# A change to a kernel

A Trainium2 kernel in raw Bass. Each change is traced through the code before it is run; then its result is given, and at the end why.

## The inputs

From the reference program:

~~~python
kernel_name = 'mk_audio_tower_d1_tok_audfeat512_r4_32d3b5'
~~~

The reference program's inputs, by name, type and shape:

~~~text
x: float32 [128, 256, 128]
L0_tok_W: float32 [1, 128]
L0_tok_b: float32 [1]
L0_attn_W_Q: float32 [128, 128]
L0_attn_W_K: float32 [128, 128]
L0_attn_W_V: float32 [128, 128]
L0_attn_W_G: float32 [128, 128]
L0_attn_W_O: float32 [128, 128]
L0_attn_gn_weight: float32 [128]
L0_attn_gn_bias: float32 [128]
L0_ffn_Wg: float32 [128, 8]
L0_ffn_W1: float32 [8, 128, 512]
L0_ffn_b1: float32 [8, 512]
L0_ffn_W2: float32 [8, 512, 128]
L0_ffn_b2: float32 [8, 128]
L0_ffn_ln_g: float32 [128]
L0_ffn_ln_b: float32 [128]
L0_ffn_out_g: float32 [128]
L0_ffn_out_b: float32 [128]
~~~

## The kernel

This version passes the check below. Parts that the changes do not touch are left out, as marked.

~~~python
from contextlib import ExitStack
import numpy as np
import concourse.bass as bass
from concourse import mybir
ALU = mybir.AluOpType
ACT = mybir.ActivationFunctionType
F32 = mybir.dt.float32
BF16 = mybir.dt.bfloat16
U32 = mybir.dt.uint32
AX_X = mybir.AxisListType.X
P = 128
B, S, D = 128, 256, 128
BLOCK, TOPK = 128, 16
ROWS = B * S // BLOCK
HALVES = ROWS // P
T = S // BLOCK * TOPK
TILES = B * T // P
GT = 4
GN = GT * P
G = TILES // GT
HEADS, DH = 8, 16
E, HID = 8, 512
HC = HID // P
EPS = 1e-5
# ... lines 25 to 31 stand in the diff
C_ROW16 = C_ROW8 + 8
C_BASE = C_ROW16 + 16
C_IOTA = C_BASE + 1
C_HALF = C_IOTA + E
C_ALL = C_HALF + 4
def constants():
    c = np.zeros((P, C_ALL), np.float32)
    p = np.arange(P)
# ... lines 40 to 53 left out
ds = bass.ds
SMALL = 14
def program(nc, x, tok_w, tok_b, wq, wk, wv, wg, wo, gn_w, gn_b, ffn_wg, w1, b1, w2, b2,
# ... lines 57 to 60 left out
    with ExitStack() as ctx:
        def sb(name, shape, dt=F32):
            return ctx.enter_context(nc.sbuf_tensor(name, shape, dt))
        def ps(name, shape):
            return ctx.enter_context(nc.psum_tensor(name, shape, F32))
        def sem(name):
            return ctx.enter_context(nc.semaphore(name))
        cst = sb("cst", [P, C_ALL])
        decay = cst[:, C_MASK:C_MASK + HEADS * P].rearrange("p (j n) -> p j n", j=4)
        ident = cst[:, C_ID:C_ID + P]
        tokw = sb("tokw", [P, D])
        tokb = sb("tokb", [P, 1])
        wq_s, wk_s, wo_s = sb("wq_s", [P, D]), sb("wk_s", [P, D]), sb("wo_s", [P, D])
        wvg = sb("wvg", [P, 2, D])
        vmean = sb("vmean", [P, HEADS])
        gnw, gnb = sb("gnw", [P, D]), sb("gnb", [P, D])
        outg, outb = sb("outg", [P, D]), sb("outb", [P, D])
        lng, lnb = sb("lng", [P, 1]), sb("lnb", [P, 1])
        wgate = sb("wgate", [P, E])
        w1_s = sb("w1_s", [P, E, HID])
        w2_s = sb("w2_s", [P, E, HC, D])
# ... lines 82 to 89 stand in the diff
        bestf = sb("bestf", [P, TOPK])
        spread = sb("spread", [P, 8, TOPK])
        index = sb("index", [P, TILES], U32)
        hsel = sb("hsel", [P, TILES, D])
        stats = sb("stats", [P, 2, GT, 6])
# ... lines 95 to 106 stand in the diff
        gvar2 = sb("gvar2", [P, GT * HEADS])
        grstd = sb("grstd", [P, GT * HEADS])
        halves = sb("halves", [P, GT * HEADS])
        gate = sb("gate", [P, GT, D])
        normed = sb("normed", [P, GT, D])
        normw = sb("normw", [P, GT, D])
        pre = sb("pre", [P, GT, D])
        th = sb("th", [P, GT, D])
        act_s = sb("act_s", [P, GT, D])
        actT = sb("actT", [P, GN])
        var2, rstd2 = sb("var2", [P, GT]), sb("rstd2", [P, GT])
        var3, rstd3 = sb("var3", [P, GT]), sb("rstd3", [P, GT])
        var4, rstd4 = sb("var4", [P, GT]), sb("rstd4", [P, GT])
        xnTg = sb("xnTg", [P, GN])
        topg, topig = sb("topg", [P, GT, 8]), sb("topig", [P, GT, 8], U32)
        hn2 = sb("hn2", [P, TILES, D])
        xhat = sb("xhat", [P, GT, D])
        xnT = sb("xnT", [P, G, GN])
        logit = sb("logit", [P, GT, E])
        top12 = sb("top12", [P, TILES, 2])
        topif = sb("topif", [P, TILES, 2])
# ... lines 128 to 133 left out
        hid = xring[:, :, :].rearrange("p a b -> p (a b)")[:, 0:2 * HC * GN].rearrange("p (a c n) -> p a c n", a=2, c=HC)
        b2hi, b2mid, b2lo = sb("b2hi", [1, E, D], BF16), sb("b2mid", [1, E, D], BF16), sb("b2lo", [1, E, D], BF16)
        b2rest, b2rest2, b2_s = (hn2[0:1, n * E:(n + 1) * E, :] for n in range(3))
        b2_parts = sb("b2_parts", [3, E, D], BF16)
        ones3 = sb("ones3", [3, P], BF16)
        acc, y, yw = ln, act_s, xhat
        yo = sb("yo", [P, 2, GT, D])
        meanvar3 = sb("meanvar3", [P, GT, 2])
# ... lines 142 to 149 stand in the diff
        s_top = sem("s_top")
# ... lines 151 to 170 stand in the diff
        s_up, s_hid, s_down, s_acc = sem("s_up"), sem("s_hid"), sem("s_down"), sem("s_acc")
# ... lines 172 to 193 stand in the diff
            sp.dma_start(tokb[:, :], tok_b.partition_broadcast(P)).then_inc(s_x0, 16)
# ... lines 195 to 205 stand in the diff
                sp.dma_start(w1_s[:, e, :], w1[e]).then_inc(s_wbig, 16)
                sp.dma_start(w2_s[:, e, :, :], w2[e].rearrange("(c p) d -> p c d", p=P)).then_inc(s_wbig, 16)
            with sp.Fori(0, G // 2) as i:
                for odd in range(2):
                    g = i * 2 + odd
                    sp.wait_ge(s_fin, (g + 1) * (GT + 3))
                    sp.dma_start(out_groups[g], yo[:, odd, :, :]).then_inc(s_out[odd], 16)
            for odd in range(2):
# ... lines 214 to 255 stand in the diff
        @block.scalar
        def _(act):
            small = [(wq_s[:, :], wq), (wk_s[:, :], wk), (wo_s[:, :], wo), (wvg[:, 0, :], wv), (wvg[:, 1, :], wg), (wgate[:, :], ffn_wg),
                     (gnw[:, :], gn_w.partition_broadcast(P)), (gnb[:, :], gn_b.partition_broadcast(P)),
                     (outg[:, :], out_g.partition_broadcast(P)), (outb[:, :], out_b.partition_broadcast(P)),
                     (lng[:, :], ln_g.unsqueeze(1)), (lnb[:, :], ln_b.unsqueeze(1)),
                     (b1_rows[:, :], b1.rearrange("e (c p) -> (e c) p", p=P)), (b2_s[:, :, :], b2.unsqueeze(0))]
# ... lines 263 to 295 stand in the diff
            with act.Fori(0, G) as g:
                for e in range(E):
                    for c in range(HC):
                        n = e * HC + c
                        act.wait_ge(s_up, g * (E * HC) + n + 1)
                        if n >= 2 * HC and c == 0:
                            act.wait_ge(s_down, g * E + e - 1)
                        nc.scalar.activation(hid[:, e % 2, c, :], bank[n % 4][:, :], ACT.Gelu_apprx_tanh,
                                             bias=b1_s[:, n:n + 1]).then_inc(s_hid, 1)
        @block.vector
# ... lines 306 to 351 stand in the diff
                                              ALU.add, ALU.add))
                nc.vector.tensor_tensor(spread[:, :, :], bestf[:, :].unsqueeze(1).to_broadcast([P, 8, TOPK]),
# ... lines 354 to 360 stand in the diff
                dve.drain()
# ... lines 362 to 424 stand in the diff
            dve.wait_ge(s_rt, 2)
            nc.vector.reciprocal(conf12[:, :, 0], esum[:, :]).then_inc(s_rt, 1)
            dve.wait_ge(s_rt, 3)
            nc.vector.tensor_tensor(conf12[:, :, 1], conf12[:, :, 0], e2[:, :], ALU.mult).then_inc(s_rt, 1)
            iota = cst[:, C_IOTA:C_IOTA + E].unsqueeze(1).to_broadcast([P, TILES, E])
            for k, pick in enumerate((pick1, pick2)):
                nc.vector.tensor_tensor(pick[:, :, :], iota, topif[:, :, k:k + 1].to_broadcast([P, TILES, E]),
                                        ALU.is_equal).then_inc(s_rt, 1)
            dve.wait_ge(s_rt, 6)
            for k, pick in enumerate((pick1, pick2)):
                nc.vector.tensor_tensor(pick[:, :, :], pick[:, :, :], conf12[:, :, k:k + 1].to_broadcast([P, TILES, E]),
                                        ALU.mult).then_inc(s_rt, 1)
# ... lines 437 to 442 left out
            with dve.Fori(0, G // 2) as i:
                for odd in range(2):
# ... lines 445 to 459 left out
                    for j in range(GT):
                        nc.vector.tensor_scalar(y[:, j, :], acc[:, j, :], meanvar3[:, j, 0:1], rstd4[:, j:j + 1],
                                                ALU.subtract, ALU.mult).then_inc(s_fin, 1)
                    dve.wait_ge(s_fin, g * (GT + 3) + GT)
                    nc.vector.tensor_tensor(yw[:, :, :], y[:, :, :], outg[:, :].unsqueeze(1).to_broadcast([P, GT, D]),
                                            ALU.mult).then_inc(s_fin, 1)
                    dve.wait_ge(s_fin, g * (GT + 3) + GT + 1)
                    nc.vector.tensor_tensor(y[:, :, :], yw[:, :, :], outb[:, :].unsqueeze(1).to_broadcast([P, GT, D]),
                                            ALU.add).then_inc(s_fin, 1)
                    dve.wait_ge(s_fin, g * (GT + 3) + GT + 2)
                    dve.wait_ge(s_out[odd], i * 16 + 1)
                    nc.vector.tensor_tensor(yo[:, odd, :, :], y[:, :, :], hsel[:, ds(g * GT, GT), :],
                                            ALU.add).then_inc(s_fin, 1)
        @block.tensor
# ... lines 474 to 540 stand in the diff
            with pe.Fori(0, G) as g:
                def up(e):
                    for c in range(HC):
                        n = e * HC + c
                        if n >= 4:
                            pe.wait_ge(s_hid, g * (E * HC) + n - 3)
                        pe.matmul(bank[n % 4][:, :], w1_s[:, e, c * P:(c + 1) * P],
                                  xnT[:, ds(g, 1), :].rearrange("p a n -> p (a n)"), start=True, stop=True).then_inc(s_up, 1)
                def lower(e):
                    pe.wait_ge(s_hid, g * (E * HC) + (e + 1) * HC)
                    pe.wait_ge(s_acc, g * (E * GT) + max(e - 1, 0) * GT + 1)
                    for j in range(GT):
                        dst = down[e % 2][:, j * D:(j + 1) * D]
                        pe.matmul(dst, ones3[:, :], b2_parts[:, e, :], start=True, stop=False)
                        for c in range(HC):
                            last = pe.matmul(dst, hid[:, e % 2, c, j * P:(j + 1) * P], w2_s[:, e, c, :],
# ... lines 557 to 577 left out
~~~

## The check

Each version is built for the chip and then run in the instruction-level simulator with its race detector on. The run must end, and the outputs must be finite and agree with the reference within bounds. A version can fail by a data race, a semaphore race, a deadlock, NaN or inf, wrong values, a read of memory that it has not written, or a refusal by the build. The simulator fills memory that was never written with NaN and refuses most reads of bytes that still belong to an earlier tile. The race detector takes semaphore waits and drains, with what follows from them, as order. Queue order serves between TensorE's matmuls and transposes, except in the row-tile case below; on another engine it does not order a compute instruction's write after an earlier compute instruction's read, whatever the distance. It also counts as data races, when nothing orders them, two engines on one PSUM bank and 32-partition quadrant, reads included; two matmuls from different row tiles of one tiling mode into one bank and quadrant; and two Pool instructions in which different Q7 cores both read or both write the same 16 partitions, the cores being counted from each operand's start partition. A wait on an engine's compute instruction covers its earlier compute instructions. Most reads of SBUF or PSUM bytes last written under another tensor's name are refused, padding included.

## Change 1, to the kernel above

~~~diff
--- before.py
+++ after.py
@@ -25,7 +25,7 @@
 LOWEST = -3.4028234663852886e38
 CH = 16
 NCH = BLOCK // CH
-RING = 4
+RING = 5
 C_MASK, C_ID = 0, HEADS * P
 C_PAR = C_ID + P
 C_ROW8 = C_PAR + 2
@@ -82,8 +82,7 @@
         b1_s = sb("b1_s", [P, E * HC])
         b1_rows = sb("b1_rows", [E * HC, P])
         xring = sb("xring", [P, RING, CH * D])
-        product = sb("product", [P, D])
-        score = sb("score", [P, BLOCK])
+        score = sb("score", [P, HALVES, BLOCK])
         score2 = sb("score2", [P, BLOCK])
         best = sb("best", [P, TOPK])
         besti = sb("besti", [P, TOPK], U32)
@@ -95,12 +94,15 @@
         meanvar = sb("meanvar", [P, GT, 2])
         meanvar2 = sb("meanvar2", [P, GT, 2])
         var1 = sb("var1", [P, GT])
-        rstd1 = sb("rstd1", [P, GT])
+        rstd1, nm1 = sb("rstd1", [P, GT]), sb("nm1", [P, GT])
+        nm2, nm3 = sb("nm2", [P, GT]), sb("nm3", [P, GT])
         ln = sb("ln", [P, GT, D])
         lnT = sb("lnT", [P, GN])
-        qeo = sb("qeo", [P, 2, GT, 2, P])
-        kT = sb("kT", [P, 2, GN])
-        vg = sb("vg", [P, 2, GT, 2, D])
+        qeo = sb("qeo", [P, GT, 2, P])
+        kT = sb("kT", [P, GN])
+        vpad = sb("vpad", [P, GT, 2, D])
+        gts = sb("gts", [P, GT, D])
+        retT = sb("retT", [P, GT, P])
         prob = sb("prob", [P, GT, HEADS, P])
         square = sb("square", [P, GN])
         gvar = sb("gvar", [P, GT * HEADS])
@@ -142,8 +144,7 @@
         stats3 = sb("stats3", [P, GT, 6])
         bank = [ps(f"bank{i}", [P, 512]) for i in range(4)]
         pscore = ps("pscore", [P, 4, 2, 2 * P])
-        ps_t1, ps_a, ps_b, ps_o = bank
-        ps_t2, ps_wo, ps_t3, ps_r = (pscore[:, i].rearrange("p a b -> p (a b)") for i in range(4))
+        ps_ret, ps_a, ps_b, ps_c = bank
         s_cst, s_x0, s_w = sem("s_cst"), sem("s_tokw"), sem("s_weights")
         s_x = [sem(f"s_xchunk{i}") for i in range(RING)]
         s_score = sem("s_score")
@@ -151,20 +152,19 @@
         s_spread = sem("s_spread")
         s_idxps = sem("s_idxps")
         s_index = sem("s_index")
-        s_gather = [sem("s_gather0"), sem("s_gather1")]
-        s_prep, s_v = sem("s_prep"), sem("s_v")
+        s_gather = [sem(f"s_gather{g}") for g in range(G)]
+        s_prep = sem("s_prep")
         s_b1t, s_b1 = sem("s_b1t"), sem("s_b1")
-        s_stat1, s_rs1, s_ln = sem("s_stat1"), sem("s_rs1"), sem("s_ln")
-        s_pow = sem("s_pow")
-        s_t1, s_lnT = sem("s_t1"), sem("s_lnT")
-        s_q, s_k, s_vg = sem("s_q"), sem("s_k"), sem("s_vg")
-        s_qc, s_kc, s_vgc = sem("s_qc"), sem("s_kc"), sem("s_vgc")
-        s_sc, s_prob, s_o = sem("s_sc"), sem("s_prob"), sem("s_o")
+        s_scoreA, s_prod, s_zero = sem("s_scoreA"), sem("s_prod"), sem("s_zero")
+        s_stat1, s_rs1, s_nm1, s_ln = sem("s_stat1"), sem("s_rs1"), sem("s_nm1"), sem("s_ln")
+        s_t1, s_lnT, s_q, s_k, s_v, s_g = (sem(n) for n in ("s_t1", "s_lnT", "s_q", "s_k", "s_v", "s_g"))
+        s_qc, s_kc, s_vc, s_gc = (sem(n) for n in ("s_qc", "s_kc", "s_vc", "s_gc"))
+        s_sc, s_prob, s_ret, s_retc, s_tret = (sem(n) for n in ("s_sc", "s_prob", "s_ret", "s_retc", "s_tret"))
         s_sq, s_gvar, s_grs = sem("s_sq"), sem("s_gvar"), sem("s_grs")
         s_gate, s_norm, s_normw, s_pre = sem("s_gate"), sem("s_norm"), sem("s_normw"), sem("s_pre")
-        s_th, s_act, s_t2, s_actT = sem("s_th"), sem("s_act"), sem("s_t2"), sem("s_actT")
-        s_wo, s_h2, s_stat2, s_rs2, s_xhat = sem("s_wo"), sem("s_h2"), sem("s_stat2"), sem("s_rs2"), sem("s_xhat")
-        s_t3, s_xnT, s_r, s_logit = sem("s_t3"), sem("s_xnT"), sem("s_r"), sem("s_logit")
+        s_th, s_act, s_tz, s_zT, s_wo = (sem(n) for n in ("s_th", "s_act", "s_tz", "s_zT", "s_wo"))
+        s_stat2, s_rs2, s_nm2, s_xhat, s_hn2 = (sem(n) for n in ("s_stat2", "s_rs2", "s_nm2", "s_xhat", "s_hn2"))
+        s_t3, s_xnT, s_r, s_logit, s_tc = (sem(n) for n in ("s_t3", "s_xnT", "s_r", "s_logit", "s_tc"))
         s_rt = sem("s_router")
         s_e2 = sem("s_e2")
         s_conft, s_confT = sem("s_conft"), sem("s_confT")
@@ -172,22 +172,29 @@
         s_b2 = sem("s_b2")
         s_y, s_stat3, s_rs3, s_fin = sem("s_y"), sem("s_stat3"), sem("s_rs3"), sem("s_fin")
         s_out = [sem("s_out0"), sem("s_out1")]
-        s_half, s_pf, s_ps, s_p3, s_xnTc = sem("s_half"), sem("s_pf"), sem("s_ps"), sem("s_p3"), sem("s_xnTc")
-        s_df, s_ds, s_d3, s_hn2 = sem("s_df"), sem("s_ds"), sem("s_d3"), sem("s_hn2")
-        s_mx, s_mi, s_tc, s_parts = sem("s_mx"), sem("s_mi"), sem("s_tc"), sem("s_parts")
+        s_half, s_w0, s_parts = sem("s_half"), sem("s_w0"), sem("s_parts")
         s_wbig = sem("s_wbig")
         down = [pscore[:, i].rearrange("p a b -> p (a b)") for i in range(2)]
         block = ctx.enter_context(nc.Block())
-        def mix_schedule(eng, first, second):
-            first(0, 0)
-            first(1, 1)
-            second(0, 0)
-            with eng.Fori(0, (G - 2) // 2) as i:
-                for odd in range(2):
-                    g = i * 2 + (1 + odd)
-                    first(g + 1, odd)
-                    second(g, 1 - odd)
-            second(G - 1, (G - 1) % 2)
+        def chunks_of(half, owner):
+            return [half * NCH + k for k in range(NCH) if (k % 3 == 2 or k == 0) == bool(owner)]
+        def here(p):
+            return not isinstance(p, int) or 0 <= p < G
+        def mix_schedule(eng, step):
+            for i in range(-2, 3):
+                step(i)
+            with eng.Fori(3, G - 2) as i:
+                step(i)
+            for i in range(G - 2, G + 3):
+                step(i)
+        def used_up(eng, c):
+            for owner, s_used in enumerate((s_score, s_scoreA)):
+                mine = [n for h in range(HALVES) for n in chunks_of(h, owner)]
+                if c in mine:
+                    eng.wait_ge(s_used, mine.index(c) + 1)
+        def scored(eng, half):
+            for owner, s_used in enumerate((s_score, s_scoreA)):
+                eng.wait_ge(s_used, sum(len(chunks_of(h, owner)) for h in range(half + 1)))
         @block.sync
         def _(sp):
             sp.dma_start(tokw[:, :], tok_w[0].partition_broadcast(P)).then_inc(s_x0, 16)
@@ -195,11 +202,11 @@
             for c in range(HALVES * NCH):
                 half, k = c // NCH, c % NCH
                 if c >= RING:
-                    sp.wait_ge(s_score, c - RING + 1)
+                    used_up(sp, c - RING)
                 sp.dma_start(xring[:, c % RING, :], x_chunks[half * P:(half + 1) * P, k, :]).then_inc(s_x[c % RING], 16)
                 if c == 3:
                     sp.dma_start(cst[:, :], consts).then_inc(s_cst, 16)
-            sp.wait_ge(s_v, 6)
+            sp.wait_ge(s_w0, 6)
             for n, part in enumerate((b2hi, b2mid, b2lo)):
                 sp.dma_start(b2_parts[n:n + 1, :, :], part[:, :, :]).then_inc(s_parts, 16)
             for e in range(E):
@@ -214,42 +221,54 @@
                 sp.wait_ge(s_out[odd], 16 * (G // 2) + 1)
         @block.gpsimd
         def _(pool):
+            nc.gpsimd.memset(vpad[:, :, :, :], 0.0).then_inc(s_zero, 1)
             nc.gpsimd.memset(halves[:, :], -0.5).then_inc(s_half, 1)
             pool.wait_ge(s_half, 1)
             def power(dst, base):
                 return nc.gpsimd.tensor_tensor(dst, base, halves[:, 0:base.shape[1]], ALU.pow)
+            def products(half):
+                for c in chunks_of(half, 1):
+                    pool.wait_ge(s_x[c % RING], 16 * (c // RING + 1))
+                    rows = xring[:, c % RING, :].rearrange("p (t d) -> p t d", d=D)
+                    nc.gpsimd.tensor_tensor(rows, rows, tokw[:, :].unsqueeze(1).to_broadcast([P, CH, D]),
+                                            ALU.mult).then_inc(s_prod, 1)
             def gather(g):
-                if g % (G // HALVES) == 0:
-                    pool.wait_ge(s_index, g // (G // HALVES) + 1)
-                if g >= 2:
-                    pool.wait_ge(s_gather[g % 2], 16 * GT * (g // 2))
                 for t in range(g * GT, (g + 1) * GT):
                     nc.gpsimd.indirect_dma_start(
                         out=hsel[:, t, :], out_offset=None, in_=x_tokens,
-                        in_offset=bass.IndirectOffsetOnAxis(ap=index[:, t:t + 1], axis=0)).then_inc(s_gather[g % 2], 16)
-            def first(g, par):
-                pool.wait_ge(s_stat1, g + 1)
-                power(rstd1[:, :], var1[:, :]).then_inc(s_rs1, 1)
-            def second(g, par):
-                pool.wait_ge(s_vgc, g * 2 + 2)
-                nc.gpsimd.tensor_tensor(gate[:, :, :], vg[:, par, :, 1, :],
-                                        gnb[:, :].unsqueeze(1).to_broadcast([P, GT, D]), ALU.add).then_inc(s_gate, 1)
-                pool.wait_ge(s_gvar, g + 1)
-                power(grstd[:, :], gvar2[:, :]).then_inc(s_grs, 1)
-                pool.wait_ge(s_norm, g + 1)
-                nc.gpsimd.tensor_tensor(normw[:, :, :], normed[:, :, :],
-                                        gnw[:, :].unsqueeze(1).to_broadcast([P, GT, D]), ALU.mult).then_inc(s_normw, 1)
-                pool.wait_ge(s_normw, g + 1)
-                pool.wait_ge(s_gate, g + 1)
-                nc.gpsimd.tensor_tensor(pre[:, :, :], normw[:, :, :], gate[:, :, :], ALU.add).then_inc(s_pre, 1)
-                pool.wait_ge(s_stat2, g * 2 + 2)
-                power(rstd2[:, :], var2[:, :]).then_inc(s_rs2, 1)
-                power(rstd3[:, :], var3[:, :]).then_inc(s_rs2, 1)
-                pool.wait_ge(s_xnT, g + 1)
-                nc.gpsimd.tensor_copy(xnT[:, ds(g, 1), :], xnTg[:, :].unsqueeze(1)).then_inc(s_xnTc, 1)
-            for g in range(G):
+                        in_offset=bass.IndirectOffsetOnAxis(ap=index[:, t:t + 1], axis=0)).then_inc(s_gather[g], 16)
+            def step(i):
+                if here(i - 1):
+                    pool.wait_ge(s_gc, i)
+                    nc.gpsimd.tensor_tensor(gate[:, :, :], gts[:, :, :],
+                                            gnb[:, :].unsqueeze(1).to_broadcast([P, GT, D]), ALU.add).then_inc(s_gate, 1)
+                if isinstance(i, int) and i == 2:
+                    pool.wait_ge(s_index, 2)
+                    for g in range(G // 2, G):
+                        gather(g)
+                if here(i - 2):
+                    pool.wait_ge(s_stat2, (i - 2) * 2 + 2)
+                    power(rstd2[:, :], var2[:, :]).then_inc(s_rs2, 1)
+                    power(rstd3[:, :], var3[:, :]).then_inc(s_rs2, 1)
+                if here(i - 1):
+                    pool.wait_ge(s_gvar, i)
+                    power(grstd[:, :], gvar2[:, :]).then_inc(s_grs, 1)
+                    pool.wait_ge(s_norm, i)
+                    nc.gpsimd.tensor_tensor(normw[:, :, :], normed[:, :, :],
+                                            gnw[:, :].unsqueeze(1).to_broadcast([P, GT, D]), ALU.mult).then_inc(s_normw, 1)
+                    pool.wait_ge(s_normw, i)
+                    pool.wait_ge(s_gate, i)
+                    nc.gpsimd.tensor_tensor(pre[:, :, :], normw[:, :, :], gate[:, :, :], ALU.add).then_inc(s_pre, 1)
+                if here(i + 2):
+                    pool.wait_ge(s_stat1, i + 3)
+                    power(rstd1[:, :], var1[:, :]).then_inc(s_rs1, 1)
+            pool.wait_ge(s_x0, 32)
+            products(0)
+            pool.wait_ge(s_index, 1)
+            for g in range(G // 2):
                 gather(g)
-            mix_schedule(pool, first, second)
+            products(1)
+            mix_schedule(pool, step)
             with pool.Fori(0, G) as g:
                 pool.wait_ge(s_stat3, g + 1)
                 power(rstd4[:, :], var4[:, :]).then_inc(s_rs3, 1)
@@ -263,33 +282,81 @@
             assert len(small) == SMALL
             for dst, src in small:
                 act.dma_start(dst, src).then_inc(s_w, 16)
-            def first(g, par):
-                act.wait_ge(s_t1, g + 1)
-                nc.scalar.activation(lnT[:, :], ps_t1[:, :], ACT.Copy).then_inc(s_lnT, 1)
-                act.wait_ge(s_q, g + 1)
-                for odd in range(2):
-                    nc.scalar.activation(qeo[:, par, :, odd, :], ps_a[:, :].rearrange("p (t n) -> p t n", t=GT), ACT.Copy,
-                                         scale=cst[:, C_PAR + odd:C_PAR + odd + 1]).then_inc(s_qc, 1)
-                act.wait_ge(s_k, g + 1)
-                nc.scalar.activation(kT[:, par, :], ps_b[:, :], ACT.Copy).then_inc(s_kc, 1)
-                for r, bank_ in enumerate((ps_a, ps_b)):
-                    act.wait_ge(s_vg, g * 2 + r + 1)
-                    nc.scalar.activation(vg[:, par, 2 * r:2 * r + 2, :, :].rearrange("p a b n -> p (a b n)"),
-                                         bank_[:, :], ACT.Copy).then_inc(s_vgc, 1)
-            def second(g, par):
-                act.wait_ge(s_o, g + 1)
-                nc.scalar.activation(square[:, :], ps_o[:, :], ACT.Square).then_inc(s_sq, 1)
-                act.wait_ge(s_pre, g + 1)
-                nc.scalar.activation(th[:, :, :], pre[:, :, :], ACT.Tanh, scale=0.5).then_inc(s_th, 1)
-                act.wait_ge(s_t2, g + 1)
-                nc.scalar.activation(actT[:, :], ps_t2, ACT.Copy).then_inc(s_actT, 1)
-                act.wait_ge(s_t3, g + 1)
-                if not (isinstance(g, int) and g == 0):
-                    act.wait_ge(s_xnTc, g + 0)
-                nc.scalar.activation(xnTg[:, :], ps_t3, ACT.Identity, scale=lng[:, 0:1], bias=lnb[:, 0:1]).then_inc(s_xnT, 1)
+            def hsel_g(g, j):
+                return hsel[:, ds(g * GT + j, 1), :].rearrange("p a d -> p (a d)")
+            def sums(half):
+                for c in chunks_of(half, 1):
+                    act.wait_ge(s_prod, [n for h in range(HALVES) for n in chunks_of(h, 1)].index(c) + 1)
+                    for t in range(CH):
+                        row = xring[:, c % RING, t * D:(t + 1) * D]
+                        n = c % NCH * CH + t
+                        last = nc.scalar.activation(row, row, ACT.Copy, accum_out=score[:, half, n:n + 1])
+                    last.then_inc(s_scoreA, 1)
+            def step(i):
+                if here(i - 2):
+                    act.wait_ge(s_tz, i - 1)
+                    nc.scalar.activation(actT[:, :], ps_b[:, :], ACT.Copy).then_inc(s_zT, 1)
+                if here(i - 1):
+                    act.wait_ge(s_ret, i)
+                    nc.scalar.activation(retT[:, :, :].rearrange("p a b -> p (a b)"), ps_ret[:, :], ACT.Copy).then_inc(s_retc, 1)
+                if here(i):
+                    act.wait_ge(s_v, i + 1)
+                    heads = ps_a[:, :].rearrange("p (t h e d) -> p t h e d", t=GT, e=2, d=DH)
+                    if isinstance(i, int) and i == 0:
+                        act.wait_ge(s_zero, 1)
+                    for odd in range(2):
+                        nc.scalar.activation(vpad[:, :, odd, :].rearrange("p t (h e d) -> p t h e d", e=2, d=DH)[:, :, :, odd, :],
+                                             heads[:, :, :, odd, :], ACT.Copy).then_inc(s_vc, 1)
+                    act.wait_ge(s_g, i + 1)
+                    if here(i - 1):
+                        act.wait_ge(s_gate, i)
+                    nc.scalar.activation(gts[:, :, :].rearrange("p a b -> p (a b)"), ps_b[:, :], ACT.Copy).then_inc(s_gc, 1)
+                if here(i - 1):
+                    act.wait_ge(s_tret, i)
+                    if here(i - 2):
+                        act.wait_ge(s_gvar, i - 1)
+                    nc.scalar.activation(square[:, :], ps_a[:, :], ACT.Square).then_inc(s_sq, 1)
+                if here(i + 1):
+                    act.wait_ge(s_t1, i + 2)
+                    nc.scalar.activation(lnT[:, :], ps_b[:, :], ACT.Copy).then_inc(s_lnT, 1)
+                if here(i - 2):
+                    act.wait_ge(s_nm2, (i - 2) * 2 + 2)
+                    if here(i - 3):
+                        act.wait_ge(s_t3, i - 2)
+                    for j in range(GT):
+                        last = nc.scalar.activation(xhat[:, j, :], hsel_g(i - 2, j), ACT.Identity,
+                                                    scale=rstd3[:, j:j + 1], bias=nm3[:, j:j + 1])
+                    last.then_inc(s_xhat, 1)
+                    for j in range(GT):
+                        nc.scalar.activation(hn2[:, ds((i - 2) * GT + j, 1), :].rearrange("p a d -> p (a d)"), hsel_g(i - 2, j),
+                                             ACT.Identity, scale=rstd2[:, j:j + 1], bias=nm2[:, j:j + 1]).then_inc(s_hn2, 1)
+                    act.wait_ge(s_t3, i - 1)
+                    nc.scalar.activation(xnTg[:, :], ps_c[:, :], ACT.Identity, scale=lng[:, 0:1], bias=lnb[:, 0:1])
+                    nc.scalar.activation(xnT[:, ds(i - 2, 1), :].rearrange("p a n -> p (a n)"), ps_c[:, :], ACT.Identity,
+                                         scale=lng[:, 0:1], bias=lnb[:, 0:1]).then_inc(s_xnT, 1)
+                if here(i + 1):
+                    act.wait_ge(s_k, i + 2)
+                    nc.scalar.activation(kT[:, :], ps_b[:, :], ACT.Copy).then_inc(s_kc, 1)
+                    act.wait_ge(s_q, i + 2)
+                    for odd in range(2):
+                        nc.scalar.activation(qeo[:, :, odd, :], ps_c[:, :].rearrange("p (t n) -> p t n", t=GT), ACT.Copy,
+                                             scale=cst[:, C_PAR + odd:C_PAR + odd + 1]).then_inc(s_qc, 1)
+                if here(i - 1):
+                    act.wait_ge(s_pre, i)
+                    nc.scalar.activation(th[:, :, :], pre[:, :, :], ACT.Tanh, scale=0.5).then_inc(s_th, 1)
+                if here(i + 2):
+                    act.wait_ge(s_nm1, i + 3)
+                    if here(i + 1):
+                        act.wait_ge(s_t1, i + 2)
+                    for j in range(GT):
+                        last = nc.scalar.activation(ln[:, j, :], hsel_g(i + 2, j), ACT.Identity,
+                                                    scale=rstd1[:, j:j + 1], bias=nm1[:, j:j + 1])
+                    last.then_inc(s_ln, 1)
             act.wait_ge(s_cst, 16)
             act.wait_ge(s_w, 16 * SMALL)
-            mix_schedule(act, first, second)
+            sums(0)
+            sums(1)
+            mix_schedule(act, step)
             act.wait_ge(s_rt, 1)
             nc.scalar.activation(e2[:, :], gap[:, :], ACT.Exp).then_inc(s_e2, 1)
             act.wait_ge(s_b1, 1)
@@ -306,46 +373,49 @@
         def _(dve):
             dve.wait_ge(s_w, 16 * SMALL)
             wv_heads = wvg[:, 0, :].rearrange("p (h d) -> p h d", h=HEADS)
-            nc.vector.tensor_reduce(vmean[:, :], wv_heads, AX_X, ALU.add).then_inc(s_v, 1)
-            dve.wait_ge(s_v, 1)
+            nc.vector.tensor_reduce(vmean[:, :], wv_heads, AX_X, ALU.add).then_inc(s_w0, 1)
+            dve.wait_ge(s_w0, 1)
             nc.vector.scalar_tensor_tensor(out=wv_heads, in0=vmean[:, :].unsqueeze(2).to_broadcast([P, HEADS, DH]),
                                            scalar=-1.0 / DH, in1=wv_heads, op0=ALU.mult, op1=ALU.add).then_inc(s_prep, 1)
             nc.vector.tensor_scalar(wo_s[:, :], wo_s[:, :], 0.5, None, ALU.mult).then_inc(s_prep, 1)
-            nc.vector.tensor_copy(b2hi[:, :, :], b2_s[:, :, :]).then_inc(s_v, 1)
-            dve.wait_ge(s_v, 2)
-            nc.vector.tensor_tensor(b2rest[:, :, :], b2_s[:, :, :], b2hi[:, :, :], ALU.subtract).then_inc(s_v, 1)
-            dve.wait_ge(s_v, 3)
-            nc.vector.tensor_copy(b2mid[:, :, :], b2rest[:, :, :]).then_inc(s_v, 1)
-            dve.wait_ge(s_v, 4)
-            nc.vector.tensor_tensor(b2rest2[:, :, :], b2rest[:, :, :], b2mid[:, :, :], ALU.subtract).then_inc(s_v, 1)
-            dve.wait_ge(s_v, 5)
-            nc.vector.tensor_copy(b2lo[:, :, :], b2rest2[:, :, :]).then_inc(s_v, 1)
+            nc.vector.tensor_copy(b2hi[:, :, :], b2_s[:, :, :]).then_inc(s_w0, 1)
+            dve.wait_ge(s_w0, 2)
+            nc.vector.tensor_tensor(b2rest[:, :, :], b2_s[:, :, :], b2hi[:, :, :], ALU.subtract).then_inc(s_w0, 1)
+            dve.wait_ge(s_w0, 3)
+            nc.vector.tensor_copy(b2mid[:, :, :], b2rest[:, :, :]).then_inc(s_w0, 1)
+            dve.wait_ge(s_w0, 4)
+            nc.vector.tensor_tensor(b2rest2[:, :, :], b2rest[:, :, :], b2mid[:, :, :], ALU.subtract).then_inc(s_w0, 1)
+            dve.wait_ge(s_w0, 5)
+            nc.vector.tensor_copy(b2lo[:, :, :], b2rest2[:, :, :]).then_inc(s_w0, 1)
             nc.vector.memset(ones3[:, :], 1.0).then_inc(s_prep, 1)
             dve.wait_ge(s_b1t, 1)
-            nc.vector.tensor_copy(b1_s[:, :], ps_t1[:, 0:E * HC]).then_inc(s_b1, 1)
+            nc.vector.tensor_copy(b1_s[:, :], ps_a[:, 0:E * HC]).then_inc(s_b1, 1)
             dve.wait_ge(s_x0, 32)
             dve.wait_ge(s_cst, 16)
-            step = 0
-            for half in range(HALVES):
-                for k in range(NCH):
-                    c = half * NCH + k
+            steps = 0
+            def chain(instruction):
+                nonlocal steps
+                steps += 1
+                instruction.then_inc(s_top, 1)
+                dve.wait_ge(s_top, steps)
+            def scores(chunks):
+                for c in chunks:
+                    half = c // NCH
                     dve.wait_ge(s_x[c % RING], 16 * (c // RING + 1))
                     for t in range(CH):
-                        n = k * CH + t
+                        n = c % NCH * CH + t
+                        row = xring[:, c % RING, t * D:(t + 1) * D]
                         last = nc.vector.tensor_tensor_reduce(
-                            out=xring[:, c % RING, t * D:(t + 1) * D], in0=xring[:, c % RING, t * D:(t + 1) * D], in1=tokw[:, :],
-                            scale=1.0, scalar=0.0, op0=ALU.mult, op1=ALU.add, accum_out=score[:, n:n + 1])
+                            out=row, in0=row, in1=tokw[:, :],
+                            scale=1.0, scalar=0.0, op0=ALU.mult, op1=ALU.add, accum_out=score[:, half, n:n + 1])
                     last.then_inc(s_score, 1)
-                def chain(instruction):
-                    nonlocal step
-                    step += 1
-                    instruction.then_inc(s_top, 1)
-                    dve.wait_ge(s_top, step)
-                dve.wait_ge(s_score, (half + 1) * NCH)
-                chain(nc.vector.tensor_scalar(score[:, :], score[:, :], tokb[:, 0:1], None, ALU.add))
-                chain(nc.vector.max(best[:, 0:8], score[:, :]))
-                chain(nc.vector.max_index(besti[:, 0:8], best[:, 0:8], score[:, :]))
-                chain(nc.vector.match_replace(score2[:, :], best[:, 0:8], score[:, :], LOWEST))
+            def select(half):
+                scored(dve, half)
+                sc = score[:, half, :]
+                chain(nc.vector.tensor_scalar(sc, sc, tokb[:, 0:1], None, ALU.add))
+                chain(nc.vector.max(best[:, 0:8], sc))
+                chain(nc.vector.max_index(besti[:, 0:8], best[:, 0:8], sc))
+                chain(nc.vector.match_replace(score2[:, :], best[:, 0:8], sc, LOWEST))
                 chain(nc.vector.max(best[:, 8:16], score2[:, :]))
                 chain(nc.vector.max_index(besti[:, 8:16], best[:, 8:16], score2[:, :]))
                 chain(nc.vector.tensor_scalar(bestf[:, :], besti[:, :], cst[:, C_BASE:C_BASE + 1], float(half * P * BLOCK),
@@ -354,7 +424,7 @@
                                         cst[:, C_ROW8:C_ROW8 + 8].unsqueeze(2).to_broadcast([P, 8, TOPK]),
                                         ALU.mult).then_inc(s_spread, 1)
                 dve.wait_ge(s_idxps, half + 1)
-                nc.vector.tensor_copy(index[:, half * 16:half * 16 + 16], ps_t1[:, 0:16]).then_inc(s_index, 1)
+                nc.vector.tensor_copy(index[:, half * 16:half * 16 + 16], ps_c[:, 0:16]).then_inc(s_index, 1)
             def statistics(stats_, meanvar_, rows):
                 for j in range(GT):
                     nc.vector.bn_stats(stats_[:, j, :], rows[j])
@@ -362,63 +432,82 @@
                 for j in range(GT):
                     nc.vector.bn_aggr(meanvar_[:, j, :], stats_[:, j, :])
                 dve.drain()
-            def first(g, par):
-                dve.wait_ge(s_gather[par], (g - par + 2) * (8 * GT))
-                rows = [hsel[:, ds(g * GT + j, 1), :].rearrange("p a d -> p (a d)") for j in range(GT)]
-                statistics(stats[:, 0], meanvar, rows)
-                nc.vector.tensor_scalar(var1[:, :], meanvar[:, :, 1], EPS, None, ALU.add).then_inc(s_stat1, 1)
-                dve.wait_ge(s_rs1, g + 1)
-                if not (isinstance(g, int) and g == 0):
-                    dve.wait_ge(s_t1, g + 0)
-                for j in range(GT):
-                    nc.vector.tensor_scalar(ln[:, j, :], rows[j], meanvar[:, j, 0:1], rstd1[:, j:j + 1],
-                                            ALU.subtract, ALU.mult).then_inc(s_ln, 1)
-            def second(g, par):
-                for t in range(GT):
-                    dve.wait_ge(s_sc, g * GT + t // 2 * 2 + 2)
+            def hsel_g(g, j):
+                return hsel[:, ds(g * GT + j, 1), :].rearrange("p a d -> p (a d)")
+            def minus_mean(dst, meanvar_, rstd):
+                return nc.vector.scalar_tensor_tensor(out=dst, in0=meanvar_[:, :, 0], scalar=-1.0, in1=rstd,
+                                                      op0=ALU.mult, op1=ALU.mult)
+            def probs(g, r):
+                dve.wait_ge(s_sc, g * 2 + r + 1)
+                for t in (2 * r, 2 * r + 1):
                     nc.vector.tensor_tensor(prob[:, t, :, :].rearrange("p (j i) n -> p j (i n)", i=2), pscore[:, :, t % 2, :],
                                             decay, ALU.mult).then_inc(s_prob, 1)
-                dve.wait_ge(s_sq, g + 1)
-                nc.vector.tensor_reduce(gvar[:, :], square[:, :].rearrange("p (a d) -> p a d", d=DH), AX_X, ALU.add)
-                dve.drain()
-                nc.vector.tensor_scalar(gvar2[:, :], gvar[:, :], 1.0 / DH, EPS, ALU.mult, ALU.add).then_inc(s_gvar, 1)
-                dve.wait_ge(s_grs, g + 1)
-                nc.vector.tensor_tensor(normed[:, :, :].rearrange("p t (h d) -> p (t h) d", d=DH),
-                                        ps_o[:, :].rearrange("p (a d) -> p a d", d=DH),
-                                        grstd[:, :].unsqueeze(2).to_broadcast([P, GT * HEADS, DH]), ALU.mult).then_inc(s_norm, 1)
-                dve.wait_ge(s_th, g + 1)
-                nc.vector.scalar_tensor_tensor(out=act_s[:, :, :], in0=th[:, :, :], scalar=1.0, in1=pre[:, :, :],
-                                               op0=ALU.add, op1=ALU.mult).then_inc(s_act, 1)
-                dve.wait_ge(s_wo, g + 1)
-                tiles = hsel[:, ds(g * GT, GT), :]
-                nc.vector.tensor_tensor(tiles, ps_wo.rearrange("p (t d) -> p t d", t=GT), tiles, ALU.add).then_inc(s_h2, 1)
-                dve.drain()
-                rows = [hsel[:, ds(g * GT + j, 1), :].rearrange("p a d -> p (a d)") for j in range(GT)]
-                statistics(stats[:, 1], meanvar2, rows)
-                nc.vector.tensor_scalar(var2[:, :], meanvar2[:, :, 1], EPS, None, ALU.add).then_inc(s_stat2, 1)
-                nc.vector.tensor_scalar(var3[:, :], meanvar2[:, :, 1], 1.0 + EPS, EPS * EPS,
-                                        ALU.mult, ALU.add).then_inc(s_stat2, 1)
-                dve.wait_ge(s_rs2, g * 2 + 2)
-                for j in range(GT):
-                    nc.vector.tensor_scalar(xhat[:, j, :], rows[j], meanvar2[:, j, 0:1], rstd3[:, j:j + 1],
-                                            ALU.subtract, ALU.mult).then_inc(s_xhat, 1)
-                for j in range(GT):
-                    nc.vector.tensor_scalar(hn2[:, ds(g * GT + j, 1), :].rearrange("p a d -> p (a d)"), rows[j],
-                                            meanvar2[:, j, 0:1], rstd2[:, j:j + 1],
-                                            ALU.subtract, ALU.mult).then_inc(s_hn2, 1)
-                dve.wait_ge(s_r, g + 1)
-                nc.vector.tensor_copy(logit[:, :, :], ps_r[:, 0:GT * E].rearrange("p (t e) -> p t e", e=E)).then_inc(s_logit, 1)
-                dve.drain()
-                for j in range(GT):
-                    nc.vector.max(topg[:, j, :], logit[:, j, :])
-                dve.drain()
-                for j in range(GT):
-                    nc.vector.max_index(topig[:, j, :], topg[:, j, :], logit[:, j, :]).then_inc(s_mi, 1)
-                nc.vector.tensor_copy(top12[:, ds(g * GT, GT), :], topg[:, :, 0:2]).then_inc(s_tc, 1)
-                dve.wait_ge(s_mi, (g + 1) * GT)
-                nc.vector.tensor_copy(topif[:, ds(g * GT, GT), :], topig[:, :, 0:2]).then_inc(s_tc, 1)
-            mix_schedule(dve, first, second)
-            dve.wait_ge(s_tc, 2 * G)
+            def step(i):
+                if here(i):
+                    probs(i, 0)
+                if here(i - 3):
+                    dve.wait_ge(s_r, i - 2)
+                    nc.vector.tensor_copy(logit[:, :, :], ps_a[:, 0:GT * E].rearrange("p (t e) -> p t e", e=E)).then_inc(s_logit, 1)
+                    dve.drain()
+                    for j in range(GT):
+                        nc.vector.max(topg[:, j, :], logit[:, j, :])
+                    dve.drain()
+                    for j in range(GT):
+                        nc.vector.max_index(topig[:, j, :], topg[:, j, :], logit[:, j, :])
+                    nc.vector.tensor_copy(top12[:, ds((i - 3) * GT, GT), :], topg[:, :, 0:2])
+                    dve.drain()
+                    nc.vector.tensor_copy(topif[:, ds((i - 3) * GT, GT), :], topig[:, :, 0:2]).then_inc(s_tc, 1)
+                if isinstance(i, int) and i in (0, 1):
+                    mine = chunks_of(1, 0)
+                    scores(mine[:3] if i == 0 else mine[3:])
+                    if i == 1:
+                        select(1)
+                if here(i - 2):
+                    dve.wait_ge(s_wo, i - 1)
+                    tiles = hsel[:, ds((i - 2) * GT, GT), :]
+                    nc.vector.tensor_tensor(tiles, ps_c[:, :].rearrange("p (t d) -> p t d", t=GT), tiles, ALU.add)
+                    dve.drain()
+                    statistics(stats[:, 1], meanvar2, [hsel_g(i - 2, j) for j in range(GT)])
+                    nc.vector.tensor_scalar(var2[:, :], meanvar2[:, :, 1], EPS, None, ALU.add).then_inc(s_stat2, 1)
+                    nc.vector.tensor_scalar(var3[:, :], meanvar2[:, :, 1], 1.0 + EPS, EPS * EPS,
+                                            ALU.mult, ALU.add).then_inc(s_stat2, 1)
+                if here(i - 1):
+                    dve.wait_ge(s_sq, i)
+                    nc.vector.tensor_reduce(gvar[:, :], square[:, :].rearrange("p (a d) -> p a d", d=DH), AX_X, ALU.add)
+                    dve.drain()
+                    nc.vector.tensor_scalar(gvar2[:, :], gvar[:, :], 1.0 / DH, EPS, ALU.mult, ALU.add).then_inc(s_gvar, 1)
+                if here(i - 2):
+                    dve.wait_ge(s_rs2, (i - 2) * 2 + 2)
+                    if here(i - 3):
+                        dve.wait_ge(s_hn2, (i - 2) * GT)
+                    minus_mean(nm2[:, :], meanvar2, rstd2[:, :]).then_inc(s_nm2, 1)
+                    minus_mean(nm3[:, :], meanvar2, rstd3[:, :]).then_inc(s_nm2, 1)
+                if here(i):
+                    probs(i, 1)
+                if here(i - 1):
+                    dve.wait_ge(s_grs, i)
+                    nc.vector.tensor_tensor(normed[:, :, :].rearrange("p t (h d) -> p (t h) d", d=DH),
+                                            ps_a[:, :].rearrange("p (a d) -> p a d", d=DH),
+                                            grstd[:, :].unsqueeze(2).to_broadcast([P, GT * HEADS, DH]), ALU.mult).then_inc(s_norm, 1)
+                if here(i + 2):
+                    if isinstance(i, int):
+                        dve.wait_ge(s_gather[i + 2], 16 * GT)
+                    else:
+                        dve.wait_ge(s_gather[G - 1], 16 * GT)
+                    statistics(stats[:, 0], meanvar, [hsel_g(i + 2, j) for j in range(GT)])
+                    nc.vector.tensor_scalar(var1[:, :], meanvar[:, :, 1], EPS, None, ALU.add).then_inc(s_stat1, 1)
+                    dve.wait_ge(s_rs1, i + 3)
+                    if here(i + 1):
+                        dve.wait_ge(s_ln, i + 2)
+                    minus_mean(nm1[:, :], meanvar, rstd1[:, :]).then_inc(s_nm1, 1)
+                if here(i - 1):
+                    dve.wait_ge(s_th, i)
+                    nc.vector.scalar_tensor_tensor(out=act_s[:, :, :], in0=th[:, :, :], scalar=1.0, in1=pre[:, :, :],
+                                                   op0=ALU.add, op1=ALU.mult).then_inc(s_act, 1)
+            scores(chunks_of(0, 0))
+            select(0)
+            mix_schedule(dve, step)
+            dve.wait_ge(s_tc, G)
             nc.vector.tensor_tensor(gap[:, :], top12[:, :, 1], top12[:, :, 0], ALU.subtract).then_inc(s_rt, 1)
             dve.wait_ge(s_e2, 1)
             nc.vector.tensor_scalar(esum[:, :], e2[:, :], 1.0, None, ALU.add).then_inc(s_rt, 1)
@@ -474,67 +563,106 @@
         def _(pe):
             pe.wait_ge(s_w, 16 * SMALL)
             pe.wait_ge(s_cst, 16)
-            pe.transpose(ps_t1[:, 0:E * HC], b1_rows[:, :], ident[0:E * HC, 0:E * HC]).then_inc(s_b1t, 1)
-            for half in range(HALVES):
+            pe.transpose(ps_a[:, 0:E * HC], b1_rows[:, :], ident[0:E * HC, 0:E * HC]).then_inc(s_b1t, 1)
+            def index_turn(half):
                 pe.wait_ge(s_spread, half + 1)
-                pe.wait_ge(s_b1, 1)
-                if half:
-                    pe.wait_ge(s_index, half)
-                pe.matmul(ps_t1[:, 0:16], spread[:, :, :].rearrange("p a b -> p (a b)"), cst[:, C_ROW16:C_ROW16 + 16],
+                pe.matmul(ps_c[:, 0:16], spread[:, :, :].rearrange("p a b -> p (a b)"), cst[:, C_ROW16:C_ROW16 + 16],
                           start=True, stop=True).then_inc(s_idxps, 1)
-            pe.wait_ge(s_prep, 3)
-            pe.wait_ge(s_index, HALVES)
             def turn(dst, src, done):
                 for j in range(GT):
                     last = pe.transpose(dst[:, j * P:(j + 1) * P], src[:, j, :], ident)
                 last.then_inc(done, 1)
-            def first(g, par):
-                pe.wait_ge(s_ln, (g + 1) * GT)
-                turn(ps_t1[:, :], ln, s_t1)
-                if not (isinstance(g, int) and g == 0):
-                    pe.wait_ge(s_vgc, g * 2)
-                pe.wait_ge(s_lnT, g + 1)
-                pe.matmul(ps_a[:, :], wq_s[:, :], lnT[:, :], start=True, stop=True).then_inc(s_q, 1)
-                pe.matmul(ps_b[:, :], wk_s[:, :], lnT[:, :], start=True, stop=True).then_inc(s_k, 1)
-                for r, bank_ in enumerate((ps_a, ps_b)):
-                    pe.wait_ge(s_kc if r else s_qc, g + 1 if r else g * 2 + 2)
-                    for t in range(2):
-                        j = 2 * r + t
-                        last = pe.matmul(bank_[:, t * 2 * D:(t + 1) * 2 * D], lnT[:, j * P:(j + 1) * P],
-                                         wvg[:, :, :].rearrange("p a n -> p (a n)"), start=True, stop=True)
-                    last.then_inc(s_vg, 1)
-            def second(g, par):
-                if not (isinstance(g, int) and g == 0):
-                    pe.wait_ge(s_xnT, g + 0)
-                    pe.wait_ge(s_logit, g + 0)
-                for t in range(GT):
-                    if t == 2:
-                        pe.wait_ge(s_prob, g * GT + 2)
+            def scores(g, r):
+                for t in (2 * r, 2 * r + 1):
                     for j in range(4):
-                        last = pe.matmul(pscore[:, j, t % 2, :], kT[32 * j:32 * j + 32, par, t * P:(t + 1) * P],
-                                         qeo[32 * j:32 * j + 32, par, t, :, :].rearrange("p i n -> p (i n)"),
+                        last = pe.matmul(pscore[:, j, t % 2, :], kT[32 * j:32 * j + 32, t * P:(t + 1) * P],
+                                         qeo[32 * j:32 * j + 32, t, :, :].rearrange("p i n -> p (i n)"),
                                          start=True, stop=True)
-                    last.then_inc(s_sc, 1)
-                for t in range(GT):
-                    pe.wait_ge(s_prob, g * GT + t + 1)
-                    for h in range(HEADS):
-                        last = pe.matmul(ps_o[:, t * D + h * DH:t * D + (h + 1) * DH], prob[:, t, h, :],
-                                         vg[:, par, t, 0, h * DH:(h + 1) * DH], start=True, stop=True)
-                last.then_inc(s_o, 1)
-                pe.wait_ge(s_act, g + 1)
-                turn(ps_t2, act_s, s_t2)
-                pe.wait_ge(s_actT, g + 1)
-                for j in range(GT):
-                    last = pe.matmul(ps_wo[:, j * D:(j + 1) * D], actT[:, j * P:(j + 1) * P], wo_s[:, :], start=True, stop=True)
-                last.then_inc(s_wo, 1)
-                pe.wait_ge(s_xhat, (g + 1) * GT)
-                turn(ps_t3, xhat, s_t3)
-                pe.wait_ge(s_xnT, g + 1)
-                for j in range(GT):
-                    last = pe.matmul(ps_r[:, j * E:(j + 1) * E], xnTg[:, j * P:(j + 1) * P], wgate[:, :], start=True, stop=True)
-                last.then_inc(s_r, 1)
-            mix_schedule(pe, first, second)
-            pe.wait_ge(s_xnTc, G)
+                last.then_inc(s_sc, 1)
+            def retention(g, r):
+                pe.wait_ge(s_prob, g * GT + 2 * r + 2)
+                for t in (2 * r, 2 * r + 1):
+                    for j in range(4):
+                        for odd in range(2):
+                            last = pe.matmul(ps_ret[32 * j:32 * j + 32, t * P:(t + 1) * P], vpad[:, t, odd, 32 * j:32 * j + 32],
+                                             prob[:, t, 2 * j + odd, :], start=(odd == 0), stop=(odd == 1))
+                if r == 1:
+                    last.then_inc(s_ret, 1)
+            def step(i):
+                if here(i):
+                    pe.wait_ge(s_kc, i + 1)
+                    pe.wait_ge(s_qc, i * 2 + 2)
+                    if here(i - 1):
+                        pe.wait_ge(s_prob, i * GT)
+                    scores(i, 0)
+                if here(i - 2):
+                    pe.wait_ge(s_act, i - 1)
+                    turn(ps_b, act_s, s_tz)
+                if here(i - 1):
+                    retention(i - 1, 1)
+                if here(i):
+                    if here(i - 2):
+                        pe.wait_ge(s_norm, i - 1)
+                    if here(i - 3):
+                        pe.wait_ge(s_logit, i - 2)
+                    for j in range(GT):
+                        last = pe.matmul(ps_a[:, j * D:(j + 1) * D], lnT[:, j * P:(j + 1) * P], wvg[:, 0, :], start=True, stop=True)
+                    last.then_inc(s_v, 1)
+                    if here(i - 2):
+                        pe.wait_ge(s_zT, i - 1)
+                    for j in range(GT):
+                        last = pe.matmul(ps_b[:, j * D:(j + 1) * D], lnT[:, j * P:(j + 1) * P], wvg[:, 1, :], start=True, stop=True)
+                    last.then_inc(s_g, 1)
+                if here(i - 2):
+                    pe.wait_ge(s_zT, i - 1)
+                    for j in range(GT):
+                        last = pe.matmul(ps_c[:, j * D:(j + 1) * D], actT[:, j * P:(j + 1) * P], wo_s[:, :], start=True, stop=True)
+                    last.then_inc(s_wo, 1)
+                if here(i - 1):
+                    pe.wait_ge(s_retc, i)
+                    if here(i):
+                        pe.wait_ge(s_vc, i * 2 + 2)
+                    if here(i - 3):
+                        pe.wait_ge(s_logit, i - 2)
+                    turn(ps_a, retT, s_tret)
+                if here(i + 1):
+                    pe.wait_ge(s_ln, i + 2)
+                    if here(i):
+                        pe.wait_ge(s_gc, i + 1)
+                    turn(ps_b, ln, s_t1)
+                if here(i):
+                    pe.wait_ge(s_prob, i * GT + 2)
+                    scores(i, 1)
+                if isinstance(i, int) and i == 1:
+                    index_turn(1)
+                if here(i - 2):
+                    pe.wait_ge(s_xhat, i - 1)
+                    turn(ps_c, xhat, s_t3)
+                if here(i + 1):
+                    pe.wait_ge(s_lnT, i + 2)
+                    pe.matmul(ps_b[:, :], wk_s[:, :], lnT[:, :], start=True, stop=True).then_inc(s_k, 1)
+                    if isinstance(i, int) and i == 1:
+                        pe.wait_ge(s_index, 2)
+                    if here(i - 2):
+                        pe.wait_ge(s_xnT, i - 1)
+                    pe.matmul(ps_c[:, :], wq_s[:, :], lnT[:, :], start=True, stop=True).then_inc(s_q, 1)
+                if here(i):
+                    if here(i - 1):
+                        pe.wait_ge(s_retc, i)
+                    pe.wait_ge(s_vc, i * 2 + 2)
+                    retention(i, 0)
+                if here(i - 2):
+                    pe.wait_ge(s_xnT, i - 1)
+                    if here(i - 1):
+                        pe.wait_ge(s_norm, i)
+                    for j in range(GT):
+                        last = pe.matmul(ps_a[:, j * E:(j + 1) * E], xnTg[:, j * P:(j + 1) * P], wgate[:, :], start=True, stop=True)
+                    last.then_inc(s_r, 1)
+            index_turn(0)
+            pe.wait_ge(s_b1, 1)
+            pe.wait_ge(s_prep, 3)
+            pe.wait_ge(s_index, 1)
+            mix_schedule(pe, step)
             pe.wait_ge(s_logit, G)
             pe.wait_ge(s_wbig, 16 * 2 * E)
             pe.wait_ge(s_parts, 48)
~~~

### Trace

1. The diff in order.
- `RING` goes 4 to 5, so `xring` and `s_x` have five slots.
- `product` goes, and `score` gains a half axis. `nm1..nm3`, `vpad`, `gts` and `retT` are new; `qeo` and `kT` lose their parity axis and `vg` goes.
- Banks are renamed `ps_ret, ps_a, ps_b, ps_c`.
- Semaphores are replaced, with one `s_gather` per group.
- The schedule becomes `step(i)` for i = -2..2, a loop over 3..5, then 6..10. Chunks are split between DVE and Pool plus ACT.
- SP waits through `used_up`. Pool has products, gathers and `step`. ACT has sums, padded v, retT, xhat, hn2 and ln. DVE has scores, select and `step`. PE has transposed retention.

2. Constants: ROWS=256, HALVES=2, NCH=8, G=8. `chunks_of` gives k=0,2,5 to Pool/ACT and 1,3,4,6,7 to DVE. Net growth is xring +8 KiB, qeo -4, kT -2, and vg's 8 KiB replaced by vpad 4, gts 2 and retT 2: about 2 KiB. Some allocations are left out, so no total can be formed. `hid` takes 4096 of the 10240 elements in xring.

3. Ring. Chunk 13 waits for chunk 8 (`s_scoreA` >= 4), 14 waits for 9 (`s_score` >= 6, DVE step 0), and 15 waits for 10. Does ACT `sums(1)` hang before DVE reaches step 0? It needs 8, 10 and 13. Chunks 8 to 12 need 3..7, all of half 0, and 13 needs 8. No cycle. Pool multiplies in place after `s_x`, ACT reads after `s_prod`, and SP refills after the last `s_scoreA` increment. Closed.

4. Step 1, second selection. PE `index_turn(1)` waits `s_spread` 2. DVE gets there after `probs(1,0)`, which needs `scores(1,0)`, issued earlier on PE. PE before that needs `s_ln` 3 (step 0), `s_gc` 2 and `s_retc` 1. `s_gc` 2 needs `s_gate` 1, and Pool's gate(0) is first in its step 1. No cycle. Pool's second gathers wait `s_index` 2, given in DVE step 1, and DVE first needs `s_gather[4]` in step 2. Closed.

5. Retention arithmetic. For t, j the output is `ps_ret[32j:32j+32, t*P...]`, with K=128, stationary vpad (32 columns, one parity nonzero) and moving `prob[:, t, 2j+odd]`. The start at odd=0 clears bits in the bank × quadrant j; the pair (t, j) finishes before the next start there, and data is not cleared (the Trainium skill's PSUM page). Both halves survive. The zero halves of vpad come from Pool's memset, awaited by `s_zero`. In `scores`, row tile j has bank j to itself.

6. PSUM reuse. ps_a: V(i) waits `s_norm` i-1 and `s_logit` i-2; tret waits `s_vc`; r(i-2) waits `s_norm` i. At i=9, r(7) has no logit wait while DVE copies r(6). It waits `s_xnT` 8, which follows ACT's `s_nm2` 16, and DVE increments that after the logit copy, so this closes. ps_b at i=8: act turn(6) after G(7) is covered by `s_act` 7, through `s_th` 7, which ACT raises after gts(7). ps_c: wo after `s_qc`, xhat turn after `s_xhat`, q after `s_xnT`; index_turn(1) is followed by the `s_index` 2 wait. pscore: `s_prob` i*4, then i*4+2.

7. SBUF reuse across engines. lnT is rewritten after `s_t1`, which PE raises after V and G; kT and qeo after `s_k` and `s_q`, which follow scores(i,1); vpad after `s_v`, which follows retention(i-1,1); square after `s_gvar`; ln after `s_t1`. act_s(i-1) waits `s_th` i, after ACT's `s_tz` wait for the older turn. These close.

8. Same-engine reuse on DVE: meanvar, stats, logit, topg, topig and gvar each have a `dve.drain()` between the last read and the next write. Closed.

9. Same-engine reuse on Pool. `pre` reads `gate`: `tensor_tensor(pre[:, :, :], normw[:, :, :], gate[:, :, :], ALU.add).then_inc(s_pre, 1)`. The next step opens with a write of the same single buffer: `pool.wait_ge(s_gc, i)` then `tensor_tensor(gate[:, :, :], gts[:, :, :], ...)`. Does anything order gate(1) after the read by pre(0)?
- Pool step 1: gate(0), grstd, `s_norm` 1, normw, waits `s_normw` 1 and `s_gate` 1, pre(0) raising `s_pre` to 1, then `s_stat1` 4 and rstd1.
- DVE raises `s_stat1` 4 in step 1 after normed(0). Its `s_th` 1 wait, the one that would carry `s_pre` 1, comes after that.
- Pool step 2 waits `s_gc` 2. ACT raises it in step 1 after `s_v` 2, `s_g` 2 and `s_gate` 1; `act.wait_ge(s_pre, 1)` comes later in the same ACT step.
- PE's G(1) follows waits on kc, qc, prob 4 and vc, none past pre(0).

No wait known to Pool before gate(1) carries `s_pre` 1. The detector does not let queue order serve for a compute instruction's write after an earlier compute instruction's read outside TensorE. This pair is unordered on every schedule, and repeats each step.

10. Is normw alike? normw(1) waits `s_norm` 2 and `s_gvar` 2, raised in DVE step 2 after act(0), which waited `s_th` 1 and so `s_pre` 1. That one closes, as does pre itself. Only gate stands at the head of the step.

11. Gathers. For a register i, DVE waits `s_gather[G - 1]` only, while rows 5 and 6 are read at i=3 and 4; `s_gather[5]` and `s_gather[6]` are never awaited. On SWDGE all 16 engines post the increment, and it is strongly ordered behind that engine's earlier writes, so on the chip the last gather's full count may cover the earlier ones. The same DMA page says two DMAs are not ordered by sharing a queue and names the completion semaphore as the order to use. Whether the detector credits gathers 5 and 6 is not settled here; this is a second possible race.

12. Weighing. Counts, banks, arithmetic and progress close. The gate rewrite against the preceding Pool read in step 2 is certain under the stated rule, and the unawaited gathers are possible and come later. The forecast is a data race, on `gate` first.

Verdict before the run: it fails with a data race (chance of passing: 22 in 100).

### Result

The version failed with a data race.

~~~text
RaceCondition: Single-core race (core 0)
READ(rstd1) without proper synchronization with prior op WRITE(rstd1) which is Pool instruction #31, but this READ is only synchronized with Pool instructions through #30.
Prior Instruction I-203 :  PL TensorTensor wait:S[s_stat1]>=2 out=[dt.float32@rstd1_set:[[4, 128], [1, 4]]] in=[dt.float32@var1_set:[[4, 128], [1, 4]], dt.float32@halves_set:[[32, 128], [1, 4]]] op=AluOpType.pow  update:S[s_rs1]++1
Current Instruction I-480 : ACT Activation wait:S[s_nm1]>=1 out=[dt.float32@ln_set:[[512, 128], [1, 128]]] in=[dt.float32@hsel_set:[[4096, 128], [1, 128]], dt.float32@nm1_set:[[4, 128], [1, 1]], dt.float32@rstd1_set:[[4, 128], [1, 1]], 0] func=ActivationFunctionType.Identity 
~~~

## Trying a fix

ACT I-480 (`s_nm1` >= 1) is a `ln` activation of group 0, reading `rstd1`; Pool I-203 (`s_stat1` >= 2) writes `rstd1` for group 1. DVE raises `s_stat1` to 2 before its wait for `s_ln` 1, which protects only `nm1`. The change moved `ln` to ACT with `scale=rstd1[:, j:j + 1]`, so DVE's queue no longer holds this write back. This repair puts Pool's write after group i+1's `s_ln`, with the wait beside that write. `rstd2` and `rstd3` are safe: the next `s_stat2` follows `s_zT`, after ACT's reads. Step 9's `gate` has the same slip and gets an `s_pre` wait; step 11's gathers 5 and 6 get their own waits.

~~~diff
--- before.py
+++ after.py
@@ -241,4 +241,6 @@
                 if here(i - 1):
                     pool.wait_ge(s_gc, i)
+                    if here(i - 2):
+                        pool.wait_ge(s_pre, i - 1)
                     nc.gpsimd.tensor_tensor(gate[:, :, :], gts[:, :, :],
                                             gnb[:, :].unsqueeze(1).to_broadcast([P, GT, D]), ALU.add).then_inc(s_gate, 1)
@@ -262,4 +264,6 @@
                 if here(i + 2):
                     pool.wait_ge(s_stat1, i + 3)
+                    if here(i + 1):
+                        pool.wait_ge(s_ln, i + 2)
                     power(rstd1[:, :], var1[:, :]).then_inc(s_rs1, 1)
             pool.wait_ge(s_x0, 32)
@@ -494,5 +498,6 @@
                         dve.wait_ge(s_gather[i + 2], 16 * GT)
                     else:
-                        dve.wait_ge(s_gather[G - 1], 16 * GT)
+                        for late in range(G // 2 + 1, G):
+                            dve.wait_ge(s_gather[late], 16 * GT)
                     statistics(stats[:, 0], meanvar, [hsel_g(i + 2, j) for j in range(GT)])
                     nc.vector.tensor_scalar(var1[:, :], meanvar[:, :, 1], EPS, None, ALU.add).then_inc(s_stat1, 1)
~~~

At step i Pool now waits for `s_ln` i+2, raised by ACT at the end of step i-1, whose needs Pool has already met, so no cycle forms. The `s_pre` count i-1 comes from Pool's previous step. Gathers 5 to 7 are all issued in Pool's step 2, so DVE's waits can be met. No space is added. The main risk is another fault hidden behind this early stop, in left-out lines or late steps; the other buffers recount as ordered. Chance of passing: 80 in 100.

The patched version passed the check.

The run confirms that the patched version passes the check; it was not run on a chip. The `s_ln` wait cures the `rstd1` fault, and the `s_pre` and gather waits were not tested alone. Given up is Pool's freedom to rewrite `rstd1` beside ACT's `ln` reads and `gate` before `pre` ends.

## Why change 1 failed

The deciding rule comes from the check's text and the code: a rewrite on one engine needs a semaphore path from the other engine's last read. Before the change DVE itself read `rstd1`, and Pool's next rewrite waited for `s_stat1`, which DVE raises after those reads and the drains in `statistics`.

The Trainium skill's architecture page says that engines run in parallel and synchronize only through semaphores. A chip could therefore scale group 0 by group 1's `rstd1` beside group 0's `nm1` (not run).

The trace in hindsight. The forecast of a data race was right, but by another cause than the one reported: step 9 decided on `gate`, while the message names `rstd1`. Step 12 is false in "on `gate` first": the reported pair belongs to groups 0 and 1 of the prologue, before any `gate` write. Step 7 went through cross-engine reuse but never listed `rstd1`, `rstd2` or `rstd3`.

The `gate` finding stands against the code, and the patched version adds `pool.wait_ge(s_pre, i - 1)` there. No run shows it as a failure of its own.

Step 11's doubt about `s_gather[5]` and `s_gather[6]` is removed by the patched version's waits. Step 2 formed no total because allocations were left out.

To carry over. When a computation moves to another engine, list every operand it reads, scale and bias included. For each one whose bytes are written again, check that the rewrite is ordered after the last read: by a wait at the rewrite for the reader or for a later compute instruction of its engine, through a chain of waits that leads back to one, or, where one engine does both, by an explicit drain.
